# A change to a kernel

A Trainium2 kernel in raw Bass. Each change is traced through the code before it is run; then its result is given, and at the end why.

## The inputs

From the reference program:

~~~python
kernel_name = 'mk_early_fusion_embed_d1_tok_img768_r4_56ce98'
~~~

The reference program's inputs, by name, type and shape:

~~~text
x: float32 [8, 3, 96, 96]
x_txt: int32 [8, 128]
mask_BS_i1_0: int32 [8, 128]
L0_tok_conv_w: float32 [192, 3, 16, 16]
L0_tok_conv_b: float32 [192]
L0_tok_pos_table: float32 [1024, 192]
L0_txt_emb_word: float32 [8000, 192]
L0_txt_emb_pos: float32 [1024, 192]
L0_txt_emb_ln_s: float32 [192]
L0_txt_emb_ln_b: float32 [192]
L0_txt_Wq: float32 [4, 192, 192]
L0_txt_bq: float32 [4, 192]
L0_txt_Wk: float32 [4, 192, 192]
L0_txt_bk: float32 [4, 192]
L0_txt_Wv: float32 [4, 192, 192]
L0_txt_bv: float32 [4, 192]
L0_txt_Wo: float32 [4, 192, 192]
L0_txt_bo: float32 [4, 192]
L0_txt_ln1_s: float32 [4, 192]
L0_txt_ln1_b: float32 [4, 192]
L0_txt_W1: float32 [4, 192, 768]
L0_txt_b1: float32 [4, 768]
L0_txt_W2: float32 [4, 768, 192]
L0_txt_b2: float32 [4, 192]
L0_txt_ln2_s: float32 [4, 192]
L0_txt_ln2_b: float32 [4, 192]
L0_attn_w_q: float32 [192, 192]
L0_attn_w_k: float32 [192, 192]
L0_attn_w_v: float32 [192, 192]
L0_attn_w_o: float32 [192, 192]
L0_attn_b_o: float32 [192]
L0_ffn_in_weight: float32 [768, 192]
L0_ffn_in_bias: float32 [768]
L0_ffn_out_weight: float32 [768, 192]
~~~

## The kernel

This version passes the check below. Parts that the changes do not touch are left out, as marked.

~~~python
from contextlib import ExitStack
import numpy as np
import concourse.bass as bass
from concourse import mybir
F32 = mybir.dt.float32
F32R = mybir.dt.float32r
I32 = mybir.dt.int32
U32 = mybir.dt.uint32
ALU = mybir.AluOpType
ACT = mybir.ActivationFunctionType
AX_X = mybir.AxisListType.X
B, T, D, H, HD, L, FF = 8, 128, 192, 12, 16, 4, 768
# ... lines 13 to 15 left out
NH = N // 2
KT, KD = 2, 96
HG, R, PADH = 3, 4, 32
QKP = HG * R * PADH
FC = FF // 128
# ... lines 21 to 23 left out
PAIRS = B // 2
STEPS = L * PAIRS
W = 64
VA = HD + 1
SCALE = 0.25
MASKED = -1e30
# ... lines 30 to 36 stand in the diff
def program(nc, a_, out):
    ctx = ExitStack()
    with ctx:
# ... lines 40 to 47 left out
        ident = sb("ident", [128, 128])
# ... lines 49 to 52 left out
        wqkv = sb("wqkv", [KD + 1, KT, 2 * QKP + D])
        wo = sb("wo", [KD + 1, KT, D])
        w1 = sb("w1", [KD + 1, KT, FF])
# ... lines 56 to 60 left out
        jwo = sb("jwo", [KD + 1, KT, D])
        jw1 = sb("jw1", [KD + 1, KT, FF])
        jw2 = sb("jw2", [128, FC, D])
# ... lines 64 to 86 left out
        pair_in = sb("pair_in", [128, 2, D])
        hT = sb("hT", [KD + 1, KT, 2 * T])
# ... lines 89 to 96 left out
        mx = sb("mx", [128, 2, H])
# ... lines 98 to 124 left out
        qpad, kpad = (joint[:, (3 + 2 * i) * 2 * D:(5 + 2 * i) * 2 * D].rearrange("p (u h c d) -> p u h c d", u=2, h=H, c=2) for i in range(2))
        jva = sb("jva", [NH, 2, H, VA])
        jq_hi, jqT = (q_[:].rearrange("p g t -> p (g t)")[0:JR * PADH, 0:JG * 2 * NH].rearrange("p (g t) -> p g t", g=JG) for q_ in (q_hi, qT))
        jk_hi, jk_lo = (k_[:].rearrange("p g u r t -> p (g u r t)")[0:JR * PADH, 0:JG * JR * 2 * NH]
# ... lines 129 to 134 left out
        jatt = sb("jatt", [NH, 2, D])
        jaT = aT[:, :, 0:2 * NH]
        jz1 = sb("jz1", [NH, 2, D])
        jn1 = sb("jn1", [NH, 2, D])
        jx1T = h1T[:, :, 0:2 * NH]
        jf = f[:, :, 0:2 * NH]
# ... lines 141 to 146 stand in the diff
        s_words = sems("s_words_loaded", PAIRS)
        dma_w = {n: sem(f"s_dma_{n}") for n in ("wqkv", "wo", "ln1", "w1", "w2", "ln2")}
        ok_w = {n: sem(f"s_ok_{n}") for n in ("wqkv", "wo", "ln1", "w1", "w2", "ln2")}
# ... lines 150 to 158 left out
        s_pair_in, s_hT_ps, s_hT = sem("s_pair_in"), sem("s_hT_psum"), sem("s_hT")
        s_qk_ps, s_kh, s_qk = sem("s_qk_psum"), sem("s_qk_high"), sem("s_qk_split")
        def qk(s, hg):
            return HG * s + hg + 1
        s_v_ps, s_va = sem("s_v_psum"), sem("s_va")
        s_score, s_masked, s_max, s_centred, s_prob, s_pT_ps, s_pT, s_pv = (sem(f"s_{n}") for n in (
            "score", "masked", "max", "centred", "prob", "pT_psum", "pT", "pv"))
# ... lines 166 to 169 left out
        s_z = sems("s_z", 2)
# ... lines 171 to 173 left out
        s_up, s_gelu, s_down = sems("s_up_psum", 3), sems("s_gelu", 3), sem("s_down_psum")
# ... lines 175 to 182 left out
        s_stored = sem("s_result_stored")
        j_qdup, j_kdup, j_va = sem("j_q_doubled"), sem("j_k_doubled"), sem("j_values")
        j_qT_ps, j_kT_ps, j_qh, j_qT, j_kh, j_kl = (sem(f"j_{n}") for n in (
# ... lines 186 to 188 left out
        def half_of(b, c):
            return 2 * b + c + 1
        def nth(b, i):
            return JS * b + i + 1
        j_rden, j_att, j_aT_ps, j_aT, j_wo_ps = (sem(f"j_{n}") for n in ("rden", "att", "aT_ps", "aT", "wo_ps"))
        j_z1, j_st, j_mv, j_ve, j_rs, j_n1 = (sem(f"j_{n}") for n in ("z1", "stats", "mean_var", "var_eps", "rstd", "n1"))
        j_x1T_ps, j_x1T, j_down = (sem(f"j_{n}") for n in ("x1T_ps", "x1T", "down"))
        j_out = sem("j_out")
        j_up, j_gelu = sems("j_up", 2), sems("j_gelu", 2)
        block = ctx.enter_context(nc.Block())
        @block.sync
        def _(sp):
# ... lines 201 to 212 left out
            def load(name, l):
# ... lines 214 to 219 left out
                else:
                    dst = {"wqkv": wqkv, "wo": wo, "w1": w1}[name]
# ... lines 222 to 256 left out
            def load_heads(b):
                for j in range(3):
                    src = qkv_dram[j][bass.ds(b, 1), :].rearrange("o (h p c) -> p (o h) c", h=H, c=2 * HD)
                    sp.dma_start(raw[j].rearrange("p h u d -> p h (u d)"), src).then_inc(s_heads[j], 16)
# ... lines 261 to 266 left out
            sp.wait_ge(s_z[1], STEPS + 1)
            for i in range(3):
                sp.wait_ge(s_qkv_stored[i], 16)
            load_heads(0)
            store_qkv(2)
# ... lines 272 to 286 stand in the diff
            g = nc.gpsimd
            pool.wait_ge(s_rows, 1)
# ... lines 289 to 311 left out
            def stage(s):
                pool.wait_ge(s_hid, s + 1)
                if not isinstance(s, int) or s > 0:
                    pool.wait_ge(s_hT_ps, s)
                g.tensor_copy(pair_in[:], hid[:, bass.ds(s, 1), :, :].rearrange("p o u d -> p (o u) d")).then_inc(s_pair_in, 1)
            def rstd(which, done):
                pool.wait_ge(s_mv[which], done)
                g.tensor_tensor(ve[which][:], mv[which][:, :, 1], eps[:, 0, :], ALU.add).then_inc(s_ve[which], 1)
                pool.wait_ge(s_ve[which], done)
                g.tensor_tensor(rs[which][:], ve[which][:], neg_half[:, 0:2], ALU.pow).then_inc(s_rs[which], 1)
            def centre_steps(s, lo, hi):
                for i in range(lo, hi):
                    u, hg = i // HG, i % HG
                    pool.wait_ge(s_max, group(s, i))
                    m = mx[:, u, R * hg:R * hg + R].unsqueeze(2).to_broadcast([128, R, T])
                    g.tensor_tensor(ps[i][:], ps[i][:], m, ALU.subtract).then_inc(s_centred, 1)
            def with_bias(y):
                pool.wait_ge(s_h1, y + 1)
# ... lines 330 to 349 stand in the diff
                step(s, False, False)
            step(STEPS - 1, False, True)
            def x_rstd(p):
                for u in range(2):
                    pool.wait_ge(s_xmv[u], p + 1)
                    g.tensor_tensor(xve[u][:], xmv[u][:, :, 1], eps[0:NH, 1, :], ALU.add).then_inc(s_xve[u], 1)
# ... lines 356 to 397 left out
        def _(act):
            a = nc.scalar
            def qk_high(s, hg, first):
# ... lines 401 to 407 stand in the diff
                    i = a.activation(k_hi[rows_, hg, :, r, :], ps_[rows_, 2 * T:4 * T].rearrange("p (u t) -> p u t", u=2), ACT.Copy)
                i.then_inc(s_kh, 1)
            def values(s, first):
                act.wait_ge(s_v_ps, s + 1)
                if not first:
                    act.wait_ge(s_pv, group(s - 1, TS - 1))
                a.activation(va[:, :, :, 0:HD], M_BANK[0][:, 0:2 * D].rearrange("p (u h d) -> p u h d", u=2, h=H), ACT.Copy).then_inc(s_va, 1)
            def transposed_attention(y, first):
                act.wait_ge(s_aT_ps, y + 1)
# ... lines 417 to 428 stand in the diff
            def prob_T(s, i, first):
                act.wait_ge(s_pT_ps, group(s, i))
                if i >= 2:
                    act.wait_ge(s_pv, group(s, i - 2))
                elif not first:
# ... lines 434 to 465 stand in the diff
                step(s, False)
            step(STEPS - 1, False, last=True)
            transposed_attention(STEPS - 1, False)
            def qkv_out(p, first):
                for i in range(6):
                    act.wait_ge(s_qkv_ps, sixth(p, i))
                    if not first:
# ... lines 473 to 498 stand in the diff
                a.activation(jps[i % 4], jps[i % 4], ACT.Exp, scale=SCALE).then_inc(j_prob_s, 1)
            def j_prob_T(b, i, first):
                act.wait_ge(j_pT_ps, nth(b, i))
# ... lines 502 to 540 stand in the diff
            v.memset(ones_row[:], 1.0).then_inc(s_z[1], 1)
            v.memset(tick[:], 0.0).then_inc(j_out, 1)
            v.memset(va[:, :, :, HD:VA], 1.0)
            for t_ in (hT, aT, h1T):
# ... lines 545 to 547 left out
            v.tensor_scalar(ids_low[:], ids[:], 0, VOCAB, ALU.is_lt, ALU.mult).then_inc(s_ids_step, 1)
            dve.wait_ge(s_ids_step, 1)
            v.tensor_tensor(ids_up[:], ids[:], ids_low[:], ALU.add).then_inc(s_ids_step, 1)
# ... lines 551 to 555 left out
            for p in range(PAIRS):
# ... lines 557 to 575 left out
                v.tensor_tensor(hid[:, p, :, :], words[:, two, :], emb_ln[:, 1:2, :].to_broadcast([T, 2, D]), ALU.add).then_inc(s_hid, 1)
# ... lines 577 to 580 left out
            for c in range(2):
                dve.wait_ge(s_img_ps[c], 1)
                v.tensor_tensor(img[:, 2 * c:2 * c + 2, :], bank[c][0:IP, 0:2 * D].rearrange("p (c d) -> p c d", c=2),
                                img_pos[:].unsqueeze(1).to_broadcast([IP, 2, D]), ALU.add).then_inc(s_img[c], 1)
            def hT_copy(s, first):
# ... lines 586 to 594 stand in the diff
                    rows_ = slice(PADH * r, PADH * r + PADH)
                    i = v.tensor_tensor(k_lo[rows_, hg, :, r, :], ps_[rows_, 2 * T:4 * T].rearrange("p (u t) -> p u t", u=2),
                                        k_hi[rows_, hg, :, r, :].bitcast(F32), ALU.subtract)
                i.then_inc(s_qk, 1)
            def mask_and_max(s, i, first):
                u, hg = i // HG, i % HG
                dve.wait_ge(s_score, group(s, i))
                if not first:
                    dve.wait_ge(s_pT_ps, group(s - 1, i))
                m = mask[:, bass.ds(s, 1), u, :].to_broadcast([128, R, T])
# ... lines 605 to 613 stand in the diff
                v.tensor_tensor(den[:], o[:, :, :, HD], pad_sum[:], ALU.add).then_inc(s_norm[1], 1)
# ... lines 615 to 619 left out
                v.tensor_tensor(att[:].rearrange("p u (h d) -> p (u h) d", h=H),
                                O_BANK[:, 0:2 * H * VA].rearrange("p (u h d) -> p (u h) d", u=2, h=H)[:, :, 0:HD],
                                rden[:].rearrange("p u h -> p (u h)").unsqueeze(2).to_broadcast([128, 2 * H, HD]), ALU.mult).then_inc(s_att, 1)
# ... lines 623 to 654 left out
            def h1T_copy(y, first):
                dve.wait_ge(s_h1T_ps, y + 1)
                if not first:
                    dve.wait_ge(s_up[2], y)
                v.tensor_copy(h1T[0:KD, :, :], M_BANK[0][0:KD, :].rearrange("p (k t) -> p k t", k=KT)).then_inc(s_h1T, 1)
            def second_sum(y):
                dve.wait_ge(s_down, y + 1)
                dve.wait_ge(s_h1b, y + 1)
                residual_stats(1, y, M_BANK[2], h1b[:])
            def second_norm(y):
# ... lines 665 to 696 stand in the diff
                i.then_inc(s_xst[u], 1)
# ... lines 698 to 743 left out
            second_norm(STEPS - 1)
            with dve.Fori(1, PAIRS) as n:
                x_pair(n)
            def j_q_split(b):
# ... lines 748 to 759 stand in the diff
                dve.wait_ge(j_score, nth(b, i))
                s_ = S_BANK[i % 2][0:NH, 0:JR * 2 * NH].rearrange("p (r t) -> p r t", r=JR)
                v.tensor_reduce(jmx[:, i, :], s_, AX_X, ALU.max).then_inc(j_max, 1)
                dve.wait_ge(j_max, JS * b + i + 1)
                if i >= 4:
                    dve.wait_ge(j_pT_ps, nth(b, i - 4))
                elif not first:
                    dve.wait_ge(j_pT_ps, nth(b - 1, i + JS - 4))
                v.tensor_tensor(jps[i % 4], s_, jmx[:, i, :].unsqueeze(2).to_broadcast([NH, JR, 2 * NH]), ALU.subtract).then_inc(j_centred, 1)
            def j_normalise(b, first):
                dve.wait_ge(j_pv, JS * (b + 1))
# ... lines 771 to 773 left out
                if not first:
                    dve.wait_ge(j_aT_ps, b)
                v.tensor_tensor(jatt[:].rearrange("p u (h d) -> p (u h) d", h=H),
# ... lines 777 to 784 stand in the diff
                    i = v.bn_stats(xst[0][:, h, :], jz1[:, h, :])
# ... lines 786 to 791 left out
            def j_norm(y, first):
                dve.wait_ge(j_mv, y + 1)
                dve.wait_ge(j_rs, y + 1)
                if not first:
                    dve.wait_ge(j_x1T_ps, y)
                for h in range(2):
                    i = v.tensor_scalar(jn1[:, h, :], jz1[:, h, :], xmv[0][:, h, 0:1], xrs[0][:, h:h + 1], ALU.subtract, ALU.mult)
                i.then_inc(j_n1, 1)
            def j_x1T_copy(y, first):
# ... lines 801 to 823 stand in the diff
                    j_k_split(b + 1, 1)
# ... lines 825 to 830 stand in the diff
            j_centre(0, 0, True)
            j_step(0, True)
            j_step(1, False, second=True)
# ... lines 834 to 841 left out
        def _(pe):
# ... lines 843 to 854 left out
            def transposed(src, dst, n, done):
                for k in range(KT):
                    for u in range(2):
                        i = t.transpose(dst[0:KD, (2 * k + u) * n:(2 * k + u + 1) * n], src[:, u, k * KD:(k + 1) * KD], ident[0:n, 0:n])
# ... lines 859 to 885 stand in the diff
                                     wqkv[0:kdim(k), k, 2 * QKP:2 * QKP + D], start=(k == 0), stop=(k == 1))
                i.then_inc(s_v_ps, 1)
            def score(s, i, first):
                u, hg = i // HG, i % HG
                if u == 0:
                    pe.wait_ge(s_qk, qk(s, hg))
                if i >= 2:
                    pe.wait_ge(s_masked, group(s, i - 2))
                elif not first:
                    pe.wait_ge(s_masked, group(s - 1, i + TS - 2))
                for part, keys in enumerate((k_hi, k_lo)):
                    m = t.matmul(S_BANK[i % 2][:, :], qT[:, hg, u * T:(u + 1) * T], keys[:, hg, u, :, :].rearrange("p r t -> p (r t)"),
                                 start=(part == 0), stop=(part == 1))
                m.then_inc(s_score, 1)
            def transpose_probs(s, i):
                pe.wait_ge(s_prob, group(s, i))
                for r in range(R):
                    m = t.transpose(T_BANK[i % 2][:, r * T:(r + 1) * T], ps[i][:, r, :], ident[:])
                m.then_inc(s_pT_ps, 1)
            def weigh(s, i, first):
                u, hg = i // HG, i % HG
                if i == 0:
                    pe.wait_ge(s_va, s + 1)
                    if not first:
                        pe.wait_ge(s_att, s)
                pe.wait_ge(s_pT, group(s, i))
                for r in range(R):
                    h = R * hg + r
                    m = t.matmul(O_BANK[:, (u * H + h) * VA:(u * H + h + 1) * VA], pT[i % 2][:, r, :], va[:, u, h, :], start=True, stop=True)
                m.then_inc(s_pv, 1)
# ... lines 916 to 928 stand in the diff
                                     start=(k == 0), stop=(k == 1))
# ... lines 930 to 935 left out
            def mlp_up(y, c):
                if c == 0:
                    pe.wait_ge(s_h1T, y + 1)
                    pe.wait_ge(ok_w["w1"], y + 1)
# ... lines 940 to 946 stand in the diff
                for c in range(3):
                    pe.wait_ge(s_gelu[c], y + 1)
# ... lines 949 to 952 left out
                i.then_inc(s_down, 1)
            def step(s, first, last=False):
                y = None if first else s - 1
                project_v(s)
                score(s, 2, first)
# ... lines 958 to 994 stand in the diff
                project_qk(0, hg)
            score(0, 0, True)
            score(0, 1, True)
# ... lines 998 to 1034 left out
                    j_project(n, u, False)
            pe.wait_ge(s_qkv_sb, 6 * PAIRS)
# ... lines 1037 to 1086 stand in the diff
                g, half = i // 2, i % 2
                if i == 0:
                    pe.wait_ge(j_qT, half_of(b, 1))
                    pe.wait_ge(j_kl, half_of(b, 1))
                if i >= 2:
                    pe.wait_ge(j_centred, nth(b, i - 2))
                elif not first:
                    pe.wait_ge(j_centred, nth(b - 1, i + JS - 2))
# ... lines 1095 to 1098 left out
            def j_transpose_probs(b, i):
                pe.wait_ge(j_prob_s, nth(b, i))
                for r in range(JR):
                    for k in range(2):
                        m = t.transpose(T_BANK[i % 2][0:NH, (2 * r + k) * NH:(2 * r + k + 1) * NH], jps[i % 4][:, r, k * NH:(k + 1) * NH], ident[0:NH, 0:NH])
                m.then_inc(j_pT_ps, 1)
            def j_weigh(b, i, first):
# ... lines 1106 to 1116 left out
            def j_step(b, first, last=False):
                y = None if first else b - 1
# ... lines 1119 to 1144 stand in the diff
                j_step(b, False)
            j_step(B - 1, False, last=True)
# ... lines 1147 to 1153 stand in the diff
    from concourse.bass_utils import run_bass_kernel_spmd
    g = {k: np.asarray(v) for k, v in inputs.items()}
# ... lines 1156 to 1167 left out
    at = np.searchsorted(np.arange(1 / 32, 1, 1 / 32, dtype=np.float32), np.arange(0, 1 - 1e-6, 1 / side, dtype=np.float32), side="right")
# ... lines 1169 to 1181 left out
        "wqkv": np.stack([np.concatenate([tiles(heads(txt("Wq")[l]), heads(txt("bq")[l])), tiles(heads(txt("Wk")[l]), heads(txt("bk")[l])),
                                          tiles(txt("Wv")[l], txt("bv")[l])], 2) for l in range(L)]),
        "wo": np.stack([tiles(txt("Wo")[l], txt("bo")[l]) for l in range(L)]),
        "w1": np.stack([tiles(txt("W1")[l], txt("b1")[l]) for l in range(L)]),
# ... lines 1186 to 1190 left out
        "jwo": tiles(g["L0_attn_w_o"].T, g["L0_attn_b_o"]),
        "jw1": tiles(g["L0_ffn_in_weight"].T, g["L0_ffn_in_bias"]),
# ... lines 1193 to 1201 left out
~~~

## The check

Each version is built for the chip and then run in the instruction-level simulator with its race detector on. The run must end, and the outputs must be finite and agree with the reference within bounds. A version can fail by a data race, a semaphore race, a deadlock, NaN or inf, wrong values, a read of memory that it has not written, or a refusal by the build. The simulator fills memory that was never written with NaN and refuses most reads of bytes that still belong to an earlier tile.

## Change 1, to the kernel above

~~~diff
--- before.py
+++ after.py
@@ -30,7 +30,6 @@
 PADKEYS = W
 EPS_TXT, EPS_JOINT = 1e-12, 1e-5
 VOCAB = 8000
-J_GELU_AT = 3
 TS = 6
 JG, JR = 4, 3
 JS = 2 * JG
@@ -141,6 +140,8 @@
         jout = sb("jout", [NH, 2, D])
         bank = [ctx.enter_context(nc.psum_tensor(f"bank{i}", [128, 512], F32)) for i in range(8)]
         S_BANK, T_BANK, O_BANK, M_BANK = bank[0:2], bank[2:4], bank[4], bank[5:8]
+        UP_AT, QK_AT = (1, 0, 2), (1, 0, 1)
+        JUP_AT, JQ_AT, JK_AT = (1, 0), (2, 1), (0, 2)
         s_ids, s_embtab, s_mask, s_patches, s_conv, s_const = (sem(f"s_{n}_loaded") for n in (
             "ids", "embtab", "mask", "patches", "conv", "const"))
         s_jw = sem("s_joint_weights_loaded")
@@ -272,15 +273,19 @@
             store_qkv(3)
             for i in range(6):
                 sp.wait_ge(s_qkv_stored[i], 16 * PAIRS)
-            with sp.Fori(1, B) as b:
-                sp.wait_ge(j_qdup, b)
-                sp.wait_ge(j_kdup, b)
-                sp.wait_ge(j_va, b)
-                load_heads(b)
+            def next_heads(b):
+                sp.wait_ge(j_qdup, b + 1)
+                sp.wait_ge(j_kdup, b + 1)
+                sp.wait_ge(j_va, b + 1)
+                load_heads(b + 1)
+            next_heads(0)
+            with sp.Fori(1, B - 1) as b:
+                next_heads(b)
                 sp.wait_ge(j_out, b + 1)
                 sp.dma_start(out[bass.ds(b - 1, 1)].rearrange("o (p u) d -> p (o u) d", u=2), jout[:]).then_inc(s_stored, 16)
-            sp.wait_ge(j_out, B + 1)
-            sp.dma_start(out[B - 1].rearrange("(p u) d -> p u d", u=2), jout[:]).then_inc(s_stored, 16)
+            for b in range(B - 2, B):
+                sp.wait_ge(j_out, b + 2)
+                sp.dma_start(out[b].rearrange("(p u) d -> p u d", u=2), jout[:]).then_inc(s_stored, 16)
             sp.wait_ge(s_stored, 16 * B)
         @block.gpsimd
         def _(pool):
@@ -330,20 +335,23 @@
                 pool.wait_ge(ok_w["w2"], y + 1)
                 g.tensor_tensor(h1b[:], h1[:], b2[:].unsqueeze(1).to_broadcast([128, 2, D]), ALU.add).then_inc(s_h1b, 1)
             def step(s, first, last):
-                centre_steps(s, 2, 3)
+                centre_steps(s, 2, 4)
                 if not first:
                     rstd(0, s)
-                centre_steps(s, 3, 4)
+                centre_steps(s, 4, 5)
                 if not first:
                     with_bias(s - 1)
-                centre_steps(s, 4, TS)
-                if not last:
-                    stage(s + 1)
+                centre_steps(s, 5, TS)
+                if not last:
+                    centre_steps(s + 1, 0, 2)
                 if not first:
                     rstd(1, s)
-                if not last:
-                    centre_steps(s + 1, 0, 2)
+                if not last and not isinstance(s, int):
+                    stage(s + 2)
+                elif not last and s + 2 < STEPS:
+                    stage(s + 2)
             stage(0)
+            stage(1)
             centre_steps(0, 0, 2)
             step(0, True, False)
             with pool.Fori(1, STEPS - 1) as s:
@@ -401,7 +409,7 @@
                 act.wait_ge(s_qk_ps, qk(s, hg))
                 if not first:
                     act.wait_ge(s_score, group(s - 1, HG + hg))
-                ps_ = M_BANK[hg % 3]
+                ps_ = M_BANK[QK_AT[hg]]
                 a.activation(q_hi[:, hg, :], ps_[:, 0:2 * T], ACT.Copy)
                 for r in range(R):
                     rows_ = slice(PADH * r, PADH * r + PADH)
@@ -417,12 +425,11 @@
                 if not first:
                     act.wait_ge(s_wo_ps, y)
                 a.activation(aT[0:KD, :, :], M_BANK[1][0:KD, :].rearrange("p (k t) -> p k t", k=KT), ACT.Copy).then_inc(s_aT, 1)
-            def gelus(y, first):
-                for c in range(3):
-                    act.wait_ge(s_up[c], y + 1)
-                    if c == 0 and not first:
-                        act.wait_ge(s_down, y)
-                    a.activation(f[:, 2 * c:2 * c + 2, :], M_BANK[(1 + c) % 3][:, :].rearrange("p (c t) -> p c t", c=2), ACT.Gelu).then_inc(s_gelu[c], 1)
+            def gelu(y, c, first=False):
+                act.wait_ge(s_up[c], y + 1)
+                if c == 0 and not first:
+                    act.wait_ge(s_down, y)
+                a.activation(f[:, 2 * c:2 * c + 2, :], M_BANK[UP_AT[c]][:, :].rearrange("p (c t) -> p c t", c=2), ACT.Gelu).then_inc(s_gelu[c], 1)
             def prob(s, i):
                 act.wait_ge(s_centred, group(s, i))
                 a.activation(ps[i][:], ps[i][:], ACT.Exp, scale=SCALE).then_inc(s_prob, 1)
@@ -434,32 +441,39 @@
                     act.wait_ge(s_pv, group(s - 1, i + TS - 2))
                 a.activation(pT[i % 2][:], T_BANK[i % 2][:, :].rearrange("p (r t) -> p r t", r=R), ACT.Copy).then_inc(s_pT, 1)
             def step(s, first, second=False, last=False):
-                prob(s, 0)
                 values(s, first)
-                prob(s, 1)
                 if not first:
                     transposed_attention(s - 1, second)
                 prob_T(s, 0, first)
+                prob_T(s, 1, first)
                 prob(s, 2)
-                prob_T(s, 1, first)
+                prob_T(s, 2, first)
                 prob(s, 3)
-                prob_T(s, 2, first)
+                prob_T(s, 3, first)
                 prob(s, 4)
-                prob_T(s, 3, first)
                 prob(s, 5)
                 if not first:
-                    gelus(s - 1, second)
+                    gelu(s - 1, 0, second)
                 prob_T(s, 4, first)
                 if not last:
                     qk_high(s + 1, 0, False)
+                if not first:
+                    gelu(s - 1, 1)
                 prob_T(s, 5, first)
                 if not last:
                     qk_high(s + 1, 1, False)
+                if not first:
+                    gelu(s - 1, 2)
+                if not last:
                     qk_high(s + 1, 2, False)
+                    prob(s + 1, 0)
+                    prob(s + 1, 1)
             act.wait_ge(s_vset, 1)
             act.wait_ge(s_pset, 1)
             for hg in range(HG):
                 qk_high(0, hg, True)
+            prob(0, 0)
+            prob(0, 1)
             step(0, True)
             step(1, False, second=True)
             with act.Fori(2, STEPS - 1) as s:
@@ -473,26 +487,27 @@
                         act.wait_ge(s_qkv_stored[i], 16 * p)
                     a.activation(qkv[i][:], bank[2 + i % 3][0:NH, 0:2 * D].rearrange("p (h d) -> p h d", h=2), ACT.Copy).then_inc(s_qkv_sb, 1)
             qkv_out(0, True)
-            gelus(STEPS - 1, False)
+            for c in range(3):
+                gelu(STEPS - 1, c)
             with act.Fori(1, PAIRS) as p:
                 qkv_out(p, False)
             def j_transposed_attention(y, first):
                 act.wait_ge(j_aT_ps, y + 1)
                 if not first:
                     act.wait_ge(j_wo_ps, y)
-                a.activation(jaT[0:KD, :, :], M_BANK[1][0:KD, 0:4 * NH].rearrange("p (k t) -> p k t", k=KT), ACT.Copy).then_inc(j_aT, 1)
+                a.activation(jaT[0:KD, :, :], M_BANK[2][0:KD, 0:4 * NH].rearrange("p (k t) -> p k t", k=KT), ACT.Copy).then_inc(j_aT, 1)
             def j_q_high(b, first):
                 for c in range(2):
                     act.wait_ge(j_qT_ps, half_of(b, c))
                     if c == 0 and not first:
                         act.wait_ge(j_score, nth(b - 1, JS - 1))
-                    a.activation(jq_hi[:, 2 * c:2 * c + 2, :], M_BANK[1 + c][0:JR * PADH, 0:4 * NH].rearrange("p (g t) -> p g t", g=2),
+                    a.activation(jq_hi[:, 2 * c:2 * c + 2, :], M_BANK[JQ_AT[c]][0:JR * PADH, 0:4 * NH].rearrange("p (g t) -> p g t", g=2),
                                  ACT.Copy).then_inc(j_qh, 1)
             def j_k_high(b, c):
                 act.wait_ge(j_kT_ps, half_of(b, c))
                 for r in range(JR):
                     rows_ = slice(PADH * r, PADH * r + PADH)
-                    i = a.activation(jk_hi[rows_, 2 * c:2 * c + 2, r, :], M_BANK[c][rows_, 0:4 * NH].rearrange("p (g t) -> p g t", g=2), ACT.Copy)
+                    i = a.activation(jk_hi[rows_, 2 * c:2 * c + 2, r, :], M_BANK[JK_AT[c]][rows_, 0:4 * NH].rearrange("p (g t) -> p g t", g=2), ACT.Copy)
                 i.then_inc(j_kh, 1)
             def j_prob(b, i):
                 act.wait_ge(j_centred, nth(b, i))
@@ -502,39 +517,53 @@
                 if i >= 2 or not first:
                     act.wait_ge(j_pv, JS * b + i - 1)
                 a.activation(jpT[i % 2], T_BANK[i % 2][0:NH, 0:JR * 2 * NH].rearrange("p (r k t) -> p r k t", r=JR, k=2), ACT.Copy).then_inc(j_pT, 1)
-            def j_gelus(y, first):
-                for c in range(2):
-                    act.wait_ge(j_up[c], y + 1)
-                    if c == 0 and not first:
-                        act.wait_ge(j_down, y)
-                    a.activation(jf[:, 3 * c:3 * c + 3, :], M_BANK[1 + c][:, 0:6 * NH].rearrange("p (c t) -> p c t", c=3), ACT.Gelu).then_inc(j_gelu[c], 1)
+            def j_gelu_of(y, c, first=False):
+                act.wait_ge(j_up[c], y + 1)
+                if c == 0 and not first:
+                    act.wait_ge(j_down, y)
+                a.activation(jf[:, 3 * c:3 * c + 3, :], M_BANK[JUP_AT[c]][:, 0:6 * NH].rearrange("p (c t) -> p c t", c=3), ACT.Gelu).then_inc(j_gelu[c], 1)
             def j_step(b, first, second=False, last=False):
-                j_prob(b, 0)
                 if not first:
                     j_transposed_attention(b - 1, second)
-                for i in range(JS):
-                    if i == J_GELU_AT and not first:
-                        j_gelus(b - 1, second)
-                    if i + 1 < JS:
-                        j_prob(b, i + 1)
-                    j_prob_T(b, i, first)
-                    if not last and i == JS - 3:
-                        j_q_high(b + 1, False)
-                    if not last and i == JS - 2:
-                        j_k_high(b + 1, 0)
+                j_prob_T(b, 0, first)
+                j_prob(b, 1)
+                j_prob(b, 2)
+                j_prob_T(b, 1, first)
+                j_prob(b, 3)
+                j_prob_T(b, 2, first)
+                j_prob(b, 4)
+                j_prob_T(b, 3, first)
+                j_prob(b, 5)
+                if not first:
+                    j_gelu_of(b - 1, 0, second)
+                j_prob_T(b, 4, first)
+                if not first:
+                    j_gelu_of(b - 1, 1)
+                j_prob(b, 6)
+                j_prob_T(b, 5, first)
+                if not last:
+                    j_q_high(b + 1, False)
+                j_prob_T(b, 6, first)
+                j_prob(b, 7)
+                if not last:
+                    j_k_high(b + 1, 0)
+                j_prob_T(b, 7, first)
                 if not last:
                     j_k_high(b + 1, 1)
+                    j_prob(b + 1, 0)
             act.wait_ge(s_pset, 3)
             j_q_high(0, True)
             j_k_high(0, 0)
             j_k_high(0, 1)
+            j_prob(0, 0)
             j_step(0, True)
             j_step(1, False, second=True)
             with act.Fori(2, B - 1) as b:
                 j_step(b, False)
             j_step(B - 1, False, last=True)
             j_transposed_attention(B - 1, False)
-            j_gelus(B - 1, False)
+            j_gelu_of(B - 1, 0)
+            j_gelu_of(B - 1, 1)
         @block.vector
         def _(dve):
             v = nc.vector
@@ -586,9 +615,9 @@
                 dve.wait_ge(s_hT_ps, s + 1)
                 if not first:
                     dve.wait_ge(s_v_ps, s)
-                v.tensor_copy(hT[0:KD, :, :], M_BANK[1][0:KD, :].rearrange("p (k t) -> p k t", k=KT)).then_inc(s_hT, 1)
+                v.tensor_copy(hT[0:KD, :, :], M_BANK[2][0:KD, :].rearrange("p (k t) -> p k t", k=KT)).then_inc(s_hT, 1)
             def qk_split(s, hg):
-                ps_ = M_BANK[hg % 3]
+                ps_ = M_BANK[QK_AT[hg]]
                 dve.wait_ge(s_kh, qk(s, hg))
                 v.scalar_tensor_tensor(qT[:, hg, :], q_hi[:, hg, :].bitcast(F32), low_rows[:, 0:1], ps_[:, 0:2 * T], ALU.mult, ALU.add)
                 for r in range(R):
@@ -605,9 +634,10 @@
                 v.tensor_tensor(ps[i][:], S_BANK[i % 2][:, :].rearrange("p (r t) -> p r t", r=R), m, ALU.add).then_inc(s_masked, 1)
                 dve.wait_ge(s_masked, group(s, i))
                 v.tensor_reduce(mx[:, u, R * hg:R * hg + R], ps[i][:], AX_X, ALU.max).then_inc(s_max, 1)
-            def normalise(s, first):
+            def padded_keys(s):
                 dve.wait_ge(s_max, group(s, TS - 1))
                 v.tensor_scalar(pad_sum[:], mx[:], 0.5 * MASKED, float(PADKEYS), ALU.is_lt, ALU.mult).then_inc(s_norm[0], 1)
+            def normalise(s, first):
                 dve.wait_ge(s_norm[0], s + 1)
                 dve.wait_ge(s_pv, group(s, TS - 1))
                 o = O_BANK[:, 0:2 * H * VA].rearrange("p (u h d) -> p u h d", u=2, h=H)
@@ -665,32 +695,30 @@
                 norm_apply(1, y, ln2, hid[:, bass.ds(y + PAIRS, 1), :, :].rearrange("p o u d -> p (o u) d"), s_hid)
             def step(s, first, second=False, last=False):
                 mask_and_max(s, 2, first)
+                mask_and_max(s, 3, first)
                 if not first:
                     first_sum(s - 1)
-                mask_and_max(s, 3, first)
+                mask_and_max(s, 4, first)
                 if not first:
                     first_norm(s - 1, second)
-                mask_and_max(s, 4, first)
-                if not first:
                     h1T_copy(s - 1, second)
                 mask_and_max(s, 5, first)
+                padded_keys(s)
                 if not last:
                     hT_copy(s + 1, False)
-                if not first:
-                    second_sum(s - 1)
-                if not last:
                     qk_split(s + 1, 0)
-                if not first:
-                    second_norm(s - 1)
-                if last:
+                    qk_split(s + 1, 1)
+                    mask_and_max(s + 1, 0, False)
+                else:
                     for u in range(2):
                         x_stats(u, u, 0)
                 normalise(s, first)
                 if not last:
-                    qk_split(s + 1, 1)
-                    mask_and_max(s + 1, 0, False)
                     qk_split(s + 1, 2)
                     mask_and_max(s + 1, 1, False)
+                if not first:
+                    second_sum(s - 1)
+                    second_norm(s - 1)
             def x_stats(u, b, n):
                 for h in range(2):
                     i = v.bn_stats(xst[u][:, h, :], x[:, bass.ds(b, 1), h, :].rearrange("p o d -> p (o d)"))
@@ -748,12 +776,12 @@
                 for c in range(2):
                     dve.wait_ge(j_qh, half_of(b, c))
                     v.scalar_tensor_tensor(jqT[:, 2 * c:2 * c + 2, :], jq_hi[:, 2 * c:2 * c + 2, :].bitcast(F32), low_rows[0:JR * PADH, 0:1],
-                                           M_BANK[1 + c][0:JR * PADH, 0:4 * NH].rearrange("p (g t) -> p g t", g=2), ALU.mult, ALU.add).then_inc(j_qT, 1)
+                                           M_BANK[JQ_AT[c]][0:JR * PADH, 0:4 * NH].rearrange("p (g t) -> p g t", g=2), ALU.mult, ALU.add).then_inc(j_qT, 1)
             def j_k_split(b, c):
                 dve.wait_ge(j_kh, half_of(b, c))
                 for r in range(JR):
                     rows_ = slice(PADH * r, PADH * r + PADH)
-                    i = v.tensor_tensor(jk_lo[rows_, 2 * c:2 * c + 2, r, :], M_BANK[c][rows_, 0:4 * NH].rearrange("p (g t) -> p g t", g=2),
+                    i = v.tensor_tensor(jk_lo[rows_, 2 * c:2 * c + 2, r, :], M_BANK[JK_AT[c]][rows_, 0:4 * NH].rearrange("p (g t) -> p g t", g=2),
                                         jk_hi[rows_, 2 * c:2 * c + 2, r, :].bitcast(F32), ALU.subtract)
                 i.then_inc(j_kl, 1)
             def j_centre(b, i, first):
@@ -777,8 +805,9 @@
                                 O_BANK[0:NH, 0:2 * H * VA].rearrange("p (u h d) -> p (u h) d", u=2, h=H)[:, :, 0:HD],
                                 jrden[:].rearrange("p u h -> p (u h)").unsqueeze(2).to_broadcast([NH, 2 * H, HD]), ALU.mult).then_inc(j_att, 1)
             def j_first_sum(y):
+                dve.wait_ge(j_out, y + 1)
                 dve.wait_ge(j_wo_ps, y + 1)
-                v.tensor_tensor(jz1[:], M_BANK[2][0:NH, 0:2 * D].rearrange("p (h d) -> p h d", h=2),
+                v.tensor_tensor(jz1[:], M_BANK[0][0:NH, 0:2 * D].rearrange("p (h d) -> p h d", h=2),
                                 x[:, bass.ds(y, 1), :, :].rearrange("p o h d -> p (o h) d"), ALU.add).then_inc(j_z1, 1)
                 dve.wait_ge(j_z1, y + 1)
                 for h in range(2):
@@ -801,23 +830,26 @@
                 dve.wait_ge(j_x1T_ps, y + 1)
                 if not first:
                     dve.wait_ge(j_up[1], y)
-                v.tensor_copy(jx1T[0:KD, :, :], M_BANK[0][0:KD, 0:4 * NH].rearrange("p (k t) -> p k t", k=KT)).then_inc(j_x1T, 1)
+                v.tensor_copy(jx1T[0:KD, :, :], M_BANK[2][0:KD, 0:4 * NH].rearrange("p (k t) -> p k t", k=KT)).then_inc(j_x1T, 1)
             def j_second_sum(y, first):
                 dve.wait_ge(j_down, y + 1)
                 if not first:
                     dve.wait_ge(s_stored, 16 * y)
-                v.tensor_tensor(jout[:], M_BANK[0][0:NH, 0:2 * D].rearrange("p (h d) -> p h d", h=2), jz1[:], ALU.add).then_inc(j_out, 1)
+                v.tensor_tensor(jout[:], M_BANK[1][0:NH, 0:2 * D].rearrange("p (h d) -> p h d", h=2), jz1[:], ALU.add).then_inc(j_out, 1)
             def j_step(b, first, second=False, last=False):
-                for i in range(1, JS):
-                    j_centre(b, i, first)
-                    if i == 1 and not first:
-                        j_first_sum(b - 1)
-                    if i == 2 and not first:
-                        j_norm(b - 1, second)
-                    if i == 3 and not first:
-                        j_x1T_copy(b - 1, second)
-                    if i == 6 and not first:
-                        j_second_sum(b - 1, second)
+                j_centre(b, 1, first)
+                j_centre(b, 2, first)
+                if not first:
+                    j_first_sum(b - 1)
+                j_centre(b, 3, first)
+                if not first:
+                    j_norm(b - 1, second)
+                j_centre(b, 4, first)
+                if not first:
+                    j_x1T_copy(b - 1, second)
+                j_centre(b, 5, first)
+                j_centre(b, 6, first)
+                j_centre(b, 7, first)
                 if not last:
                     j_q_split(b + 1)
                     j_k_split(b + 1, 0)
@@ -825,6 +857,8 @@
                 j_normalise(b, first)
                 if not last:
                     j_centre(b + 1, 0, False)
+                if not first:
+                    j_second_sum(b - 1, second)
             j_q_split(0)
             j_k_split(0, 0)
             j_k_split(0, 1)
@@ -859,27 +893,25 @@
                 i.then_inc(done, 1)
             def kdim(k):
                 return KD + k
-            def project_in(s, y=None):
+            def project_in(s):
                 pe.wait_ge(s_pair_in, s + 1)
-                if y is not None:
-                    pe.wait_ge(s_gelu[0], y + 1)
-                transposed(pair_in, M_BANK[1], T, s_hT_ps)
+                transposed(pair_in, M_BANK[2], T, s_hT_ps)
             def project_qk(s, hg, y=None):
                 if hg == 0:
                     pe.wait_ge(s_hT, s + 1)
                     pe.wait_ge(ok_w["wqkv"], s + 1)
-                    if y is not None:
-                        pe.wait_ge(s_gelu[2], y + 1)
-                if hg == 2 and y is not None:
-                    pe.wait_ge(s_z[1], y + 2)
+                if hg == 2:
+                    pe.wait_ge(s_qk, qk(s, 0))
+                elif y is not None:
+                    pe.wait_ge(s_gelu[hg], y + 1)
                 for j in range(2):
                     c = j * QKP + hg * 128
                     for k in range(KT):
-                        i = t.matmul(M_BANK[hg % 3][:, j * 2 * T:(j + 1) * 2 * T], wqkv[0:kdim(k), k, c:c + 128],
+                        i = t.matmul(M_BANK[QK_AT[hg]][:, j * 2 * T:(j + 1) * 2 * T], wqkv[0:kdim(k), k, c:c + 128],
                                      hT[0:kdim(k), k, :], start=(k == 0), stop=(k == 1))
                 i.then_inc(s_qk_ps, 1)
             def project_v(s):
-                pe.wait_ge(s_qk, qk(s, 0))
+                pe.wait_ge(s_qk, qk(s, 1))
                 for u in range(2):
                     for k in range(KT):
                         i = t.matmul(M_BANK[0][:, u * D:(u + 1) * D], hT[0:kdim(k), k, u * T:(u + 1) * T],
@@ -916,13 +948,12 @@
             def transpose_attention(y, last=False):
                 pe.wait_ge(s_att, y + 1)
                 if not last:
-                    pe.wait_ge(s_qk, qk(y + 1, 1))
+                    pe.wait_ge(s_qk, qk(y + 1, 2))
                 transposed(att, M_BANK[1], T, s_aT_ps)
             def project_out(y, last=False):
                 pe.wait_ge(s_aT, y + 1)
                 pe.wait_ge(ok_w["wo"], y + 1)
-                if not last:
-                    pe.wait_ge(s_qk, qk(y + 1, 2))
+                pe.wait_ge(s_z[1], y + 1)
                 for u in range(2):
                     for k in range(KT):
                         i = t.matmul(M_BANK[2][:, u * D:(u + 1) * D], aT[0:kdim(k), k, u * T:(u + 1) * T], wo[0:kdim(k), k, :],
@@ -940,7 +971,7 @@
                 for q in range(2):
                     m = 2 * c + q
                     for k in range(KT):
-                        i = t.matmul(M_BANK[(1 + c) % 3][:, q * 2 * T:(q + 1) * 2 * T], w1[0:kdim(k), k, m * 128:(m + 1) * 128],
+                        i = t.matmul(M_BANK[UP_AT[c]][:, q * 2 * T:(q + 1) * 2 * T], w1[0:kdim(k), k, m * 128:(m + 1) * 128],
                                      h1T[0:kdim(k), k, :], start=(k == 0), stop=(k == 1))
                 i.then_inc(s_up[c], 1)
             def mlp_down(y):
@@ -958,37 +989,42 @@
                 if not first:
                     transpose_attention(y)
                 transpose_probs(s, 0)
+                score(s, 3, first)
                 if not first:
                     project_out(y)
-                score(s, 3, first)
                 weigh(s, 0, first)
                 transpose_probs(s, 1)
                 score(s, 4, first)
                 weigh(s, 1, first)
                 transpose_probs(s, 2)
+                score(s, 5, first)
                 weigh(s, 2, first)
                 if not first:
                     mlp_in(y)
                 transpose_probs(s, 3)
-                score(s, 5, first)
-                if not first:
-                    for c in range(3):
-                        mlp_up(y, c)
+                if not first:
+                    mlp_up(y, 0)
+                if not last:
+                    project_in(s + 1)
                 weigh(s, 3, first)
                 transpose_probs(s, 4)
-                if not last:
-                    project_in(s + 1, y)
+                if not first:
+                    mlp_up(y, 1)
+                if not last:
+                    project_qk(s + 1, 0, y)
                 weigh(s, 4, first)
+                transpose_probs(s, 5)
+                if not first:
+                    mlp_up(y, 2)
+                if not last:
+                    project_qk(s + 1, 1, y)
+                    score(s + 1, 0, False)
+                weigh(s, 5, first)
+                if not last:
+                    project_qk(s + 1, 2)
                 if not first:
                     mlp_down(y)
-                transpose_probs(s, 5)
-                if not last:
-                    project_qk(s + 1, 0, y)
-                weigh(s, 5, first)
-                if not last:
-                    project_qk(s + 1, 1)
-                    score(s + 1, 0, False)
-                    project_qk(s + 1, 2, y)
+                if not last:
                     score(s + 1, 1, False)
             project_in(0)
             for hg in range(HG):
@@ -1037,50 +1073,60 @@
             pe.wait_ge(s_z[1], STEPS + 1)
             pe.wait_ge(s_xT[0], PAIRS)
             pe.wait_ge(s_xT[1], PAIRS)
-            def j_heads(b, y=None):
-                for pad, made, done, at in ((qpad, j_qdup, j_qT_ps, (1, 2)), (kpad, j_kdup, j_kT_ps, (0, 1))):
-                    pe.wait_ge(made, b + 1)
-                    for c in range(2):
-                        if at[c] == 0 and y is not None:
-                            pe.wait_ge(j_out, y + 2)
-                        if pad is kpad and c == 1:
-                            pe.wait_ge(j_qT, half_of(b, 0))
-                        for g in range(2):
-                            for h in range(2):
-                                h0 = JR * (2 * c + g)
-                                i = t.transpose(M_BANK[at[c]][0:JR * PADH, (2 * g + h) * NH:(2 * g + h + 1) * NH],
-                                                pad[:, h, h0:h0 + JR].rearrange("p r c d -> p (r c d)"), ident[0:NH, 0:NH])
-                        i.then_inc(done, 1)
+            def j_queries(b, y=None):
+                pe.wait_ge(j_qdup, b + 1)
+                for c in range(2):
+                    if c == 1 and y is not None:
+                        pe.wait_ge(j_gelu[0], y + 1)
+                    split_heads(qpad, c, M_BANK[JQ_AT[c]], j_qT_ps)
+            def j_keys(b, y=None):
+                pe.wait_ge(j_kdup, b + 1)
+                for c in range(2):
+                    if c == 1:
+                        pe.wait_ge(j_qT, half_of(b, 0))
+                    elif y is not None:
+                        pe.wait_ge(j_gelu[1], y + 1)
+                    split_heads(kpad, c, M_BANK[JK_AT[c]], j_kT_ps)
+            def split_heads(pad, c, dst, done):
+                for g in range(2):
+                    for h in range(2):
+                        h0 = JR * (2 * c + g)
+                        i = t.transpose(dst[0:JR * PADH, (2 * g + h) * NH:(2 * g + h + 1) * NH],
+                                        pad[:, h, h0:h0 + JR].rearrange("p r c d -> p (r c d)"), ident[0:NH, 0:NH])
+                i.then_inc(done, 1)
             def j_transpose_attention(y, last=False):
                 pe.wait_ge(j_att, y + 1)
                 if not last:
                     pe.wait_ge(j_kl, half_of(y + 1, 1))
-                transposed(jatt, M_BANK[1], NH, j_aT_ps)
+                transposed(jatt, M_BANK[2], NH, j_aT_ps)
             def j_project_out(y):
                 pe.wait_ge(j_aT, y + 1)
                 for h in range(2):
                     for k in range(KT):
-                        i = t.matmul(M_BANK[2][0:NH, h * D:(h + 1) * D], jaT[0:kdim(k), k, h * NH:(h + 1) * NH], jwo[0:kdim(k), k, :],
+                        i = t.matmul(M_BANK[0][0:NH, h * D:(h + 1) * D], jaT[0:kdim(k), k, h * NH:(h + 1) * NH], jwo[0:kdim(k), k, :],
                                      start=(k == 0), stop=(k == 1))
                 i.then_inc(j_wo_ps, 1)
             def j_mlp_in(y):
                 pe.wait_ge(j_n1, y + 1)
-                transposed(jn1, M_BANK[0], NH, j_x1T_ps)
-            def j_mlp_up(y):
-                pe.wait_ge(j_x1T, y + 1)
-                for c in range(2):
-                    for q in range(3):
-                        m = 3 * c + q
-                        for k in range(KT):
-                            i = t.matmul(M_BANK[1 + c][:, q * 2 * NH:(q + 1) * 2 * NH], jw1[0:kdim(k), k, m * 128:(m + 1) * 128],
-                                         jx1T[0:kdim(k), k, :], start=(k == 0), stop=(k == 1))
-                    i.then_inc(j_up[c], 1)
-            def j_mlp_down(y):
+                transposed(jn1, M_BANK[2], NH, j_x1T_ps)
+            def j_mlp_up(y, c):
+                if c == 0:
+                    pe.wait_ge(j_x1T, y + 1)
+                    pe.wait_ge(j_out, y + 1)
+                for q in range(3):
+                    m = 3 * c + q
+                    for k in range(KT):
+                        i = t.matmul(M_BANK[JUP_AT[c]][:, q * 2 * NH:(q + 1) * 2 * NH], jw1[0:kdim(k), k, m * 128:(m + 1) * 128],
+                                     jx1T[0:kdim(k), k, :], start=(k == 0), stop=(k == 1))
+                i.then_inc(j_up[c], 1)
+            def j_mlp_down(y, b=None):
                 pe.wait_ge(j_gelu[0], y + 1)
                 pe.wait_ge(j_gelu[1], y + 1)
+                if b is not None:
+                    pe.wait_ge(j_qT, half_of(b, 1))
                 for h in range(2):
                     for c in range(FC):
-                        i = t.matmul(M_BANK[0][0:NH, h * D:(h + 1) * D], jf[:, c, h * NH:(h + 1) * NH], jw2[:, c, :],
+                        i = t.matmul(M_BANK[1][0:NH, h * D:(h + 1) * D], jf[:, c, h * NH:(h + 1) * NH], jw2[:, c, :],
                                      start=(c == 0), stop=(c == FC - 1))
                 i.then_inc(j_down, 1)
             def j_scores(b, i, first):
@@ -1119,26 +1165,48 @@
                 j_scores(b, 1, first)
                 if not first:
                     j_transpose_attention(y)
-                for i in range(JS):
-                    j_transpose_probs(b, i)
-                    if i == 0 and not first:
-                        j_project_out(y)
-                    if i == 3 and not first:
-                        j_mlp_up(y)
-                    if i == 5 and not first:
-                        j_mlp_down(y)
-                    if i + 2 < JS:
-                        j_scores(b, i + 2, first)
-                    if i == JS - 3 and not last:
-                        j_heads(b + 1, y)
-                    if i >= 1:
-                        j_weigh(b, i - 1, first)
-                    if i == 2 and not first:
-                        j_mlp_in(y)
-                j_weigh(b, JS - 1, first)
+                j_transpose_probs(b, 0)
+                j_scores(b, 2, first)
+                if not first:
+                    j_project_out(y)
+                j_weigh(b, 0, first)
+                j_transpose_probs(b, 1)
+                j_scores(b, 3, first)
+                j_weigh(b, 1, first)
+                j_transpose_probs(b, 2)
+                j_scores(b, 4, first)
+                j_weigh(b, 2, first)
+                if not first:
+                    j_mlp_in(y)
+                j_transpose_probs(b, 3)
+                j_scores(b, 5, first)
+                if not first:
+                    j_mlp_up(y, 0)
+                j_weigh(b, 3, first)
+                j_transpose_probs(b, 4)
+                j_scores(b, 6, first)
+                if not first:
+                    j_mlp_up(y, 1)
+                j_weigh(b, 4, first)
+                j_transpose_probs(b, 5)
+                j_scores(b, 7, first)
+                if not last:
+                    j_queries(b + 1, y)
+                j_weigh(b, 5, first)
+                j_transpose_probs(b, 6)
+                if not last:
+                    j_keys(b + 1, y)
+                j_weigh(b, 6, first)
+                j_transpose_probs(b, 7)
+                if not first and not last:
+                    j_mlp_down(y, b + 1)
+                elif not first:
+                    j_mlp_down(y)
+                j_weigh(b, 7, first)
                 if not last:
                     j_scores(b + 1, 0, False)
-            j_heads(0)
+            j_queries(0)
+            j_keys(0)
             j_scores(0, 0, True)
             j_step(0, True)
             with pe.Fori(1, B - 1) as b:
@@ -1147,7 +1215,8 @@
             j_transpose_attention(B - 1, last=True)
             j_project_out(B - 1)
             j_mlp_in(B - 1)
-            j_mlp_up(B - 1)
+            for c in range(2):
+                j_mlp_up(B - 1, c)
             j_mlp_down(B - 1)
 def kernel(**inputs):
     import concourse.bacc as bacc
~~~

### Trace

1. The hunks in order.
 - Constants: `J_GELU_AT` goes; `UP_AT=(1,0,2)`, `QK_AT=(1,0,1)`, `JUP_AT=(1,0)`, `JQ_AT=(2,1)`, `JK_AT=(0,2)` place work on `M_BANK`.
 - SP: `next_heads(b)` loads heads b+1 before result b-1 is stored; the last two stores are peeled.
 - Pool: `centre_steps` regrouped; `stage(1)` early, then `stage(s+2)` at the end of a step.
 - ACT: `gelu` and `j_gelu_of` one chunk at a time; `prob(s+1,0..1)` and `j_prob(b+1,0)` moved into the previous step.
 - DVE: hT read from M2; `padded_keys` split off; `second_sum`/`second_norm` last; `x_stats` earlier; joint banks changed; `j_first_sum` waits `j_out`; `j_second_sum` last.
 - PE: new banks, waits and order in both phases.

2. Text banks, middle step s, y=s-1.
 - M0: `project_v(s)` waits `qk(s,1)`, the split that read M0. `values` reads it, and `weigh(s,0)` waits `s_va` before `mlp_in`. `mlp_up(y,1)` follows the `s_h1T` wait of chunk 0. `project_qk(s+1,1,y)` waits `s_gelu[1]`.
 - M1: `transpose_attention` waits `qk(s,2)`; `mlp_up(y,0)` follows `s_aT`; `project_qk(s+1,0,y)` waits `s_gelu[0]`; hg=2 waits `s_qk, qk(s,0)` evaluated for s+1, the hg=0 reader.

3. M2: `project_out(y)` waits `s_z[1] >= y+1`. The memset of `ones_row` gives 1, so `second_sum(y-1)` gives y+1; for y=0 the base meets the wait. `project_in(s+1)` comes after `mlp_in(y)`, whose input needs `first_sum(y)`, the M2 reader. `mlp_up(y,2)` follows `project_qk(s+1,0)`, which waits `s_hT`. `mlp_down` waits all three gelus before the sum that `second_sum` reads from M2. Step 0 has y=None: M0 is covered by `s_va`, M1 by `score(0,2)` waiting `qk(0,2)`, M2 by `s_hT`.

4. Does the text loop close a cycle? PE passes tp0, score 3, project_out, weigh 0, tp1, score 4, weigh 1, tp2, score 5, weigh 2, mlp_in. `prob(s,0)` and `prob(s,1)` are done in ACT step s-1. DVE `first_sum` follows mm3, Pool `rstd(0,s)` follows centre 3, DVE mm4 has score 4, then `first_norm`. That releases mlp_in and `h1T_copy`. mm5 has score 5, so Pool centre 5 and ACT `prob(s,5)` run. `gelu(0)` has mlp_up 0, already issued.
 After it: project_qk 0 needs gelu 0 and `hT_copy`; weigh 4 needs pT4, after gelu 0; tp5 needs prob 5. project_qk 1 needs gelu 1, preceded on ACT by qk_high 0, whose input exists. score(s+1,0) needs split 0. weigh 5 needs pT5. mlp_down needs gelu 2, after qk_high 1. score(s+1,1) follows, then mm(s+1,1), `second_sum`, `rstd(1,s)`, `second_norm`. No cycle.

5. Pool staging. `stage(s)` waits `s_hT_ps >= s`, so the single `pair_in` is free. In step s, `stage(s+2)` waits `s_hid >= s+3`: `second_norm(s-2)`, end of DVE step s-1, and `project_in(s+1)` in PE step s. Both come. What of the last loop trip? `Fori(1, STEPS-1)` runs s=1..14 and s is no int, so s=14 runs `stage(16)`. It waits `s_hid >= 17` (4 embeddings and second_norm 0..12: met) and `s_hT_ps >= 16` (project_in(15), in PE step 14). It reads `hid` slot 16, which `second_norm(12)` writes at `y + PAIRS`. A redundant copy into `pair_in` after its last printed reader; the count 17 upsets no `wait_ge`. Harmless.

6. `padded_keys(s)` reads `mx`; `mask_and_max(s+1,0)` writes `mx[:,0,0:4]` before `normalise` waits `s_norm[0]`. Is the overwrite ordered? The reduce waits `s_masked` of a later DVE instruction in a strict FIFO engine, so the read is finished. Pool's reads of `mx` are covered by `s_pT_ps group(s,0)`, which follows centring and exp. `pad_sum` is consumed under `s_norm[1]` before the next `padded_keys`.

7. Other text buffers. `ps[i]` is rewritten after `s_pT_ps`; `q_hi`/`k_hi` after `s_score group(s-1, HG+hg)`; `hT` after `s_v_ps`; `f` after `s_down`. T_BANK: tp(i) comes after weigh(i-2), which waits `s_pT`. `h1b` is rewritten by `with_bias(y)` after `s_h1`, which follows `second_sum(y-1)` on DVE.

8. `x_stats(u, u, 0)` in the last step now precedes `second_sum(14)` and `second_norm(14)`. Its printed body has no wait for `x`. Who writes `x` and what orders it stands in left-out lines. Pair 0 rests on `hid` slot 16, done in DVE step 13, two steps before. If the ordering came through a wait in `norm_apply`, the move could expose a race; no printed line shows that. It remains a risk.

9. Joint banks, step b, y=b-1.
 - M2: `j_transpose_attention` waits `j_kl half_of(b,1)`, the keys c=1 reader. `j_mlp_in` follows `j_aT`. Queries c=0 follow `j_x1T`. Keys c=1 wait `j_qT half_of(b,0)` for b+1.
 - M0: `j_project_out` is behind the same `j_kl`; `j_mlp_up(y,1)` follows `j_n1`, after `j_first_sum`; keys c=0 wait `j_gelu[1]`.
 - M1: `j_mlp_up(y,0)` waits `j_out >= y+1`, which is `j_second_sum(y-1)` with base 1 from `tick`; queries c=1 wait `j_gelu[0]`; `j_mlp_down(y,b+1)` waits `j_qT half_of(b+1,1)`, the split that read M1.
 The first step is covered by `j_scores(0,0)` waiting both `j_qT` and `j_kl`.

10. Joint order. ACT prob 3 before pT2: centre 3 needs score 3 (after tp1) and `j_first_sum`, whose project_out is already issued. prob 4 before pT3: centre 4 needs score 4 after tp2. prob 5 needs `j_x1T_copy`, hence mlp_in, after weigh 2. prob 6 needs score 6, issued before weigh 4. Keys c=1 need q_split, after centre 7; score 7 precedes. prob 7 follows pT6 and tp6, both issued after keys and before tp7. k_high 0 has its transposes, then pT7, k_high 1, and `j_scores(b+1,0)` last. `jz1` is rewritten only after `j_out y+1`. No cycle on the printed lines; Pool's joint order is left out.

11. SP. `next_heads(0)` loads 1. Trips b=1..6 load b+1=2..7, wait `j_out >= b+1` and store b-1=0..5. The peeled pair waits 8 and 9 and stores 6 and 7: eight stores, 128. Heads b+1 are needed in step b, while `j_second_sum(b-1)` closes that step; loading first avoids a cycle. `j_second_sum(y)` waits `s_stored >= 16*y`, so `jout` is free. `raw` is free through `j_qdup`, `j_kdup`, `j_va`.

12. Tails. `j_mlp_up(7,0)` waits `j_out >= 8`: `j_second_sum(6)` ends DVE step 7. `gelu(15,c)` waits `s_down >= 15`, met in PE step 15. `M_BANK` use in the left-out text tail cannot be checked.

13. Weighing: no printed access lacks an order and no cycle was found. The riskiest new reuse is M2 by `project_out`, closed by `pe.wait_ge(s_z[1], y + 1)`, and M1 by `j_mlp_down`, closed by `j_qT, half_of(b, 1)`. What is left is the moved `x_stats` and the unseen tail, where a data race would be the likeliest failure. The forecast is a pass.

Verdict before the run: it passes the check (chance of passing: 79 in 100).

### Result

The version passed the check.

## Why change 1 passed

A near version failed with a data race:

~~~text
RaceCondition: Single-core race (core 0)
READ(mx) without proper synchronization with prior op WRITE(mx) which is DVE instruction #90, but this READ is only synchronized with DVE instructions through #89.
Prior Instruction I-1328 : DVE TensorReduce wait:S[s_masked]>=7 out=[dt.float32@mx_set:[[24, 128], [1, 4]]] in=[dt.float32@ps0_set:[[512, 128], [128, 4], [1, 128]]] op=AluOpType.max axis=AxisListType.X  update:S[s_max]++1
[cut]
~~~

From that version to this one:

~~~diff
--- before.py
+++ after.py
@@ -635,7 +635,8 @@
                 dve.wait_ge(s_masked, group(s, i))
                 v.tensor_reduce(mx[:, u, R * hg:R * hg + R], ps[i][:], AX_X, ALU.max).then_inc(s_max, 1)
-            def normalise(s, first):
+            def padded_keys(s):
                 dve.wait_ge(s_max, group(s, TS - 1))
                 v.tensor_scalar(pad_sum[:], mx[:], 0.5 * MASKED, float(PADKEYS), ALU.is_lt, ALU.mult).then_inc(s_norm[0], 1)
+            def normalise(s, first):
                 dve.wait_ge(s_norm[0], s + 1)
                 dve.wait_ge(s_pv, group(s, TS - 1))
@@ -703,4 +704,5 @@
                     h1T_copy(s - 1, second)
                 mask_and_max(s, 5, first)
+                padded_keys(s)
                 if not last:
                     hT_copy(s + 1, False)
@@ -804,4 +806,5 @@
                                 jrden[:].rearrange("p u h -> p (u h)").unsqueeze(2).to_broadcast([NH, 2 * H, HD]), ALU.mult).then_inc(j_att, 1)
             def j_first_sum(y):
+                dve.wait_ge(j_out, y + 1)
                 dve.wait_ge(j_wo_ps, y + 1)
                 v.tensor_tensor(jz1[:], M_BANK[0][0:NH, 0:2 * D].rearrange("p (h d) -> p h d", h=2),
~~~

The tight place is `mx`. DVE now runs `mask_and_max(s + 1, 0, False)` before `normalise(s, first)`. That call writes `mx[:, 0, 0:4]`, and `pad_sum` for step s must be taken from `mx` before it does. `padded_keys(s)` stands right after `mask_and_max(s, 5, first)`. Its `dve.wait_ge(s_max, group(s, TS - 1))` then covers every reduce issued so far, and the read precedes the next overwrite. `normalise` no longer reads `mx`; it takes `pad_sum`, behind `s_norm[0]`.

In the near version the `tensor_scalar` was still inside `normalise`. For step 0 its wait asked for `s_max` 6, while the newest writer was the reduce with `S[s_masked]>=7` and output `[1, 4]`. This is `mask_and_max(1, 0)`, DVE #90, and the read was synchronized only through #89. Even with a larger wait, `pad_sum` would have used four maxima of step 1. The kernel before the change kept the same lines safe by calling `normalise(s, first)` before `mask_and_max(s + 1, 0, False)`.

The deciding rule comes from the message: a read must be synchronized with the latest write, on the same engine too. The DVE page agrees that a same-engine read-after-write is not safe by issue order.

On a chip. No chip run of this version is shown, and a pass in the simulator leaves that open.

The trace in hindsight. The forecast was right. Step 6 decided it: it found the new overwrite of `mx` and closed it in the write-after-read direction. It left out the wait `s_max, group(s, TS - 1)` ahead of the `padded_keys` read, which is what the near version's message turns on, and step 13 ranked PSUM reuse as riskier. Step 10 is false where it says of pT6 and tp6 "both issued after keys": PE issues `j_transpose_probs(b, 6)` before `j_keys(b + 1, y)`. No cycle follows from the true order either. Step 8 (the writers of `x`), step 10 (Pool's joint order) and step 12 (the text tail) rested on left-out lines. The pass settles those doubts for the simulator only.

To carry over. When a later step's producer is moved ahead of an earlier step's consumer of the same buffer on one engine, check that each read waits for the newest write issued before it and still sees its own step's values. Move the read ahead of the overwrite, as `padded_keys` does.
